# A change to a kernel

A Trainium2 kernel in raw Bass. Each change is traced through the code before it is run; then its result is given, and at the end why.

## The inputs

From the reference program:

~~~python
kernel_name = 'mk_hybrid_d2_jaxref_r8_9fb59e'
~~~

The reference program's inputs, by name, type and shape:

~~~text
L0_attn_a_x: float32 [8, 512, 128]
L0_attn_a_Wq: float32 [128, 128]
L0_attn_a_bq: float32 [128]
L0_attn_a_Wk: float32 [128, 128]
L0_attn_a_bk: float32 [128]
L0_attn_a_Wv: float32 [128, 128]
L0_attn_a_bv: float32 [128]
L0_attn_b_Wq: float32 [128, 128]
L0_attn_b_bq: float32 [128]
L0_attn_b_Wk: float32 [128, 128]
L0_attn_b_bk: float32 [128]
L0_attn_b_Wv: float32 [128, 128]
L0_attn_b_bv: float32 [128]
L0_attn_b_Wo: float32 [128, 128]
L0_attn_b_bo: float32 [128]
L0_attn_b_rel_table: float32 [255, 8]
L0_ffn_fast_b: float32 [16, 16]
L0_ffn_w_fc: float32 [512, 128]
L0_ffn_w_proj: float32 [128, 512]
L0_ffn_u: float32 [512, 16]
L0_ffn_v: float32 [16, 128]
L0_ffn_gate: float32 []
L1_attn_a_Wq: float32 [64, 64]
L1_attn_a_Wk: float32 [64, 64]
L1_attn_a_Wv: float32 [64, 64]
L1_attn_a_Wo: float32 [128, 64]
L1_attn_a_bo: float32 [128]
L1_attn_b_w_in: float32 [384, 128]
L1_attn_b_b_in: float32 [384]
L1_attn_b_w_out: float32 [128, 128]
L1_attn_b_b_out: float32 [128]
L1_ffn_W_base: float32 [128, 128]
L1_ffn_b_base: float32 [128]
L1_ffn_W_enc: float32 [8, 128, 32]
L1_ffn_b_enc: float32 [8, 32]
L1_ffn_W_dec: float32 [8, 32, 128]
L1_ffn_b_dec: float32 [8, 128]
L1_ffn_W_down: float32 [8, 128, 64]
L1_ffn_b_down: float32 [8, 64]
L1_ffn_W_up: float32 [8, 64, 128]
L1_ffn_b_up: float32 [8, 128]
L1_ffn_connected_idx: int32 [8]
~~~

## The kernel

This version passes the check below. Parts that the changes do not touch are left out, as marked.

~~~python
from contextlib import ExitStack
import concourse.bass as bass
from concourse import mybir
ALU = mybir.AluOpType
ACT = mybir.ActivationFunctionType
AX = mybir.AxisListType
F32 = mybir.dt.float32
BF16 = mybir.dt.bfloat16
I32 = mybir.dt.int32
P = 128
B, T, E = 8, 512, 128
NT = T // P
H = 16
HG, HPG = 4, 4
HT = T // 2
QU = 4
NU = HG * 2 * QU
COLS = HPG * HT // QU
POS, FULL, WINDOW = 0, 1, 2
DHEAD = (8, 4, 8)
A_UNITS = (((0, 0, 1), (1, 1, 2)), ((2, 0, 3),), ((3, 0, 4),))
RING = 3
HID = 512
FT = HID // P
RANK = 16
NA, AH, AR = 8, 32, 64
MAXLEN = 128
NREL = 2 * MAXLEN - 1
IB = 64
TAPS = 4
DELTAS = (192, 128, 64, 0, -64, -128)
RTL = 512
RWC = DELTAS[0] + TAPS - 1 + P + MAXLEN
ROWS = 64
SLOTS_Q = (0, 1, 2, 0, 1, 0)
SLOTS_K = (0, 0, 0, 1, 1, 2)
VC = 16
PREP_AT = 0
NEG = -1e30
EPS = 1e-5
PACK = AR + E + 1
PREP_SECTIONS = (
# ... lines 43 to 45 left out
SECTIONS = (
# ... lines 47 to 53 left out
OFF = {}
WCOLS = 0
# ... lines 56 to 58 left out
PREP_COLS = 0
# ... lines 60 to 62 left out
MISC = frozenset(("turnx", "a_v", "a_q", "a_k", "a_out", "proj_v", "proj_q", "proj_k", "spread", "weigh", "renorm", "unturn",
                  "outproj", "hidden", "ffn_out", "enc", "dec", "total", "down", "up"))
LAGS = {"norm_a": 1, "norm_b": 1, "norm_c": 1, "newton": 0.5, "normalise": 0.5, "turnx": 3, "rest": 0, "ffn_out": 4, "down": 3}
DVE_LINKS = {"norm_a": NT, "norm_b": NT, "norm_c": 4, "newton": 3, "rest": 1, "a_out": 1, "renorm": 1, "bias": 1, "pick": 1, "select": 1}
POOL_LINKS = {"rest": 1}
class Event:
    def __init__(self, kind, args, counts):
        self.kind, self.args, self.c = kind, args, counts
def banks_of(u):
    return 2 if u[0] == "mha" and u[1] != WINDOW else 1
class Section:
    def __init__(self, base, trips=1):
        self.base, self.trips, self.c, self.events, self.marks = dict(base), trips, {}, [], {}
        self.filled = []
    def add(self, kind, *args):
        c = self.c
        if kind == "shift":
            c["banks"] = c.get("banks", 0) + banks_of(args)
        for k, n in ((kind, 1), ("misc", int(kind in MISC)), ("dve", DVE_LINKS.get(kind, 0)),
                     ("pool", POOL_LINKS.get(kind, 0))):
            if n:
                c[k] = c.get(k, 0) + n
        self.events.append(Event(kind, args, dict(c)))
    def after(self):
        return {k: self.base.get(k, 0) + self.trips * self.c.get(k, 0) for k in set(self.base) | set(self.c)}
def norm_events(x):
    return [("norm_a", x), ("norm_b",), ("norm_c",)] + [("newton", i) for i in range(3)] + [("normalise", x)]
def head_events(b):
    ffn = [*norm_events("xa"), ("turnx", "xnT")]
    ffn += [("hidden", t) for t in range(FT)] + [("ffn_out", "xa")]
    norm = [*norm_events("xa"), ("turnx", "xnT0")]
    first = [("load", b), *norm_events("xin"), ("turnx", "xnT"),
             ("a_v",), ("a_q",), ("a_k",)]
    return first, ffn + norm + proj_events(POS) + [("repeat", 0), ("spread", 0, 0), ("spread", 0, 1)]
def proj_events(a):
    return [("proj_q", a), ("proj_k", a), ("rest", a), ("proj_v", a), ("middle", a), ("low", a)]
def out_events(a, src, dst):
    return [("bias", a, src, dst), ("unturn", a), ("outproj", a, dst)]
def routed_events(x):
    ev = [*norm_events(x), ("turnx", "xnT")]
    ev += [("enc", 0), ("enc", 1)] + [("dec", n) for n in range(NA)] + [("total",)]
    ev += [("pick", n) for n in range(1, 9)] + [("select", n) for n in range(NA - 1)] + [("selected",), ("down",), ("up", x)]
    return ev
def mid1_events():
    ev = out_events(POS, "xa", "xb") + [*norm_events("xb"), ("turnx", "xnT")]
    ev += [("hidden", t) for t in range(FT)] + [("ffn_out", "xb")]
    return ev + [*norm_events("xb"), ("turnx", "xnT")] + proj_events(FULL)
def mid2_events():
    ev = out_events(FULL, "xb", "xc") + routed_events("xc")
    return ev + [*norm_events("xc"), ("turnx", "xnT")] + proj_events(WINDOW)
def tail_events(b):
    return out_events(WINDOW, "xc", "xout"), routed_events("xout") + [("store", b)]
def lag(e):
    if e == ("norm_a", "xin"):
        return 6
    return LAGS.get(e[0], 3 if e[0] in MISC else 0.3)
def pipeline(sec, units, light):
    steps = len(units) + 4 if units else 0
    due = {}
    for lo, hi, events in light:
        total, at, slot = sum(lag(e) for e in events[1:]), 0, 0
        for m, e in enumerate(events):
            at += lag(e) if m else 0
            slot = max(slot, int(3 * lo + 3 * (hi - lo) * at / max(total, 1)))
            if e[0] not in MISC:
                slot += (2 - slot) % 3
            due.setdefault(slot, []).append(e)
    last = max([steps - 1] + [k // 3 for k in due])
    marks = sec.marks
    for k in range(last + 1):
        if k < len(units):
            u = units[k]
            need = 0
            if u[0] == "a":
                need = marks["a_k"]
            elif u[1] == POS and u[2] % QU == 0:
                need = marks["spread", u[2] // QU]
            m = len(sec.filled)
            sec.filled.append(((sec.filled[-1][0] if m else 0) + banks_of(u), banks_of(u)))
            if m >= RING:
                before = sec.filled[m - RING]
            else:
                before = (m + 1 - RING, 1) if sec.base else None
            sec.add("scores", *u, before, need)
        for e in due.get(3 * k, []):
            add_light(sec, e)
        if 0 <= k - 2 < len(units):
            sec.add("shift", *units[k - 2])
            marks[units[k - 2]] = sec.c["banks"]
        heavy = []
        if 0 <= k - 3 < len(units) and units[k - 3][0] == "mha":
            _, a, u = units[k - 3]
            if u % QU == QU - 1:
                heavy.append(("weigh", a, u // QU, marks[units[k - 3]]))
        if 0 <= k - 4 < len(units) and units[k - 4][0] == "mha":
            _, a, u = units[k - 4]
            if u % (2 * QU) == 2 * QU - 1:
                heavy.append(("renorm", a, u // (2 * QU)))
        if k < len(units) and units[k][0] == "mha" and units[k][1] == POS:
            u = units[k][2]
            nxt = u // QU + 1
            if nxt < 2 * HG and u % QU in (0, 1):
                heavy.append(("spread", nxt, u % QU))
                if u % QU == 1 and nxt % 2 == 1 and nxt + 1 < 2 * HG:
                    heavy.append(("repeat", nxt // 2 + 1))
        for e in due.get(3 * k + 1, []):
            add_light(sec, e)
        if 0 <= k - 1 < len(units):
            sec.add("turn", *units[k - 1])
        for e in heavy + due.get(3 * k + 2, []):
            add_light(sec, e)
def add_light(sec, e):
    if e[0] == "norm_a":
        e = e + (sec.marks.get("x", 0),)
    if e[0] == "a_out":
        e = e + (sec.marks[("a", next(i for i, segs in enumerate(A_UNITS) for s in segs if s[0] == e[1]))],)
    if e[0] == "store":
        e = e + (sec.marks["x"],)
    if e[0] in ("rest", "pick"):
        e = e + (sec.marks["proj_k" if e[0] == "rest" else "total"],)
    sec.add(*e)
    if e[0] in ("a_out", "outproj", "ffn_out", "up"):
        sec.marks["x"] = sec.c["misc"]
    if e[0] in ("a_k", "proj_k", "total"):
        sec.marks[e[0]] = sec.c["misc"]
    if e[0] == "spread":
        sec.marks["spread", e[1]] = sec.c["misc"]
def plan():
    mha = [[("mha", a, u) for u in range(NU)] for a in range(3)]
    single = [("a", i) for i in range(len(A_UNITS))]
    outs = [("a_out", t) for t in range(NT)]
    def iteration(sec, tail, head, nxt):
        light = []
        units = list(mha[FULL])
        if head is not None:
            first, rest = head_events(head)
            units = units[:8] + single + units[8:]
            light += [(0, 7, first), (11, 13, outs), (14, len(units) - 2, rest)]
        full_done = len(units) + 4
        if nxt:
            units += mha[POS] + mha[WINDOW]
            pos_done = len(units) - NU + 4
            mid2_to = pos_done - 6
        else:
            mid2_to = full_done + 30
        if tail is not None:
            outs_, rest = tail_events(tail)
            light.append((full_done - 2, full_done, outs_))
        light.append((full_done + 1, mid2_to, mid2_events()))
        if nxt:
            mid1_to = pos_done + 16 if tail is not None else len(units)
            light.append((pos_done, mid1_to, mid1_events()))
            if tail is not None:
                light.append((mid1_to + 1, len(units) + 2, rest))
        pipeline(sec, units, light)
        if not nxt:
            pipeline(sec, mha[WINDOW], [(0, 20, rest)])
    sections = []
    sec = Section({})
    first, rest = head_events(0)
    for e in first:
        add_light(sec, e)
    pipeline(sec, single, [(5, 6, outs), (7, 8, rest)])
    pipeline(sec, mha[POS], [])
    for e in mid1_events():
        add_light(sec, e)
    iteration(sec, None, 1, True)
    sections.append(sec)
    sec = Section(sec.after(), trips=B - 2)
    iteration(sec, 0, 2, True)
    sections.append(sec)
    sec = Section(sec.after())
    iteration(sec, B - 2, None, False)
    for part in tail_events(B - 1):
        for e in part:
            add_light(sec, e)
    sections.append(sec)
    return sections
def build(nc: bass.Bass, x: bass.AP, packed: bass.AP, cidx: bass.AP, out: bass.AP):
    relpad = nc.dram_tensor("relpad_scratch", (8, RTL), F32, kind="Internal").ap()
    sections = plan()
    with ExitStack() as ctx:
        def sb(name, shape, dt=F32):
            return ctx.enter_context(nc.sbuf_tensor(name, shape, dt))
        def sem(name):
            return ctx.enter_context(nc.semaphore(name))
        W = sb("W", [P, WCOLS])
        PT = sb("PT", [P, 2, NT * HPG * HT])
        PREP = PT[:, :, :].rearrange("p u n -> p (u n)")[:, 0:PREP_COLS]
        TERN = PT[:, :, :].rearrange("p u n -> p (u n)")[:, PREP_COLS:PREP_COLS + 5 * HID].rearrange(
            "p (n i) -> p n i", n=5)
        relrow = PT[:, :, :].rearrange("p u n -> p (u n)")[0:8, PREP_COLS + 5 * HID:PREP_COLS + 5 * HID + RTL]
        def w(name, rows=P):
            o, n = OFF[name]
            return W[0:rows, o:o + n] if o < WCOLS else PREP[0:rows, o - WCOLS:o - WCOLS + n]
# ... lines 258 to 273 left out
        X = {n: sb(n, [P, NT, E]) for n in ("xin", "xa", "xb", "xc", "xout")}
# ... lines 275 to 283 left out
        QF = sb("QF", [P, T])
        KF = sb("KF", [P, T])
        Q3 = sb("Q3", [P, 3, T], BF16)
        K3 = sb("K3", [P, 3, T], BF16)
        VA = sb("VA", [P, NT, E + 2])
        QOs = [sb(f"QO{i}", [P, H, T], BF16) for i in range(2)]
        KOs = [sb(f"KO{i}", [P, H, T], BF16) for i in range(2)]
        VO = [sb(f"VO{a}", [P, NT, H, VC]) for a in range(3)]
        WR = sb("WR", [P, HPG, 16, 8])
        QH = sb("QH", [P, 2, HPG, HT])
        MX = sb("MX", [P, RING, COLS], BF16)
        NM = sb("NM", [P, RING, 2])
        DG = sb("DG", [P, RING, 2, P], BF16)
        OS = sb("OS", [P, T])
        rec = sb("rec", [P, NT, HPG])
        AN = [sb(f"AN{a}", [P, NT, E]) for a in range(3)]
        ATT = sb("ATT", [E, T])
        Qrest, Krest = ATT, xn[:, :, :].rearrange("p t e -> p (t e)")
        arec = sb("arec", [P, 1])
        HB = sb("HB", [P, FT, T])
        EH, DF = HB[:, 0:2, :], HB[:, 2:4, :]
        PTA = HB[:, 0:len(A_UNITS), :]
        sq = sb("sq", [P, T], BF16)
        MID = sb("MID", [P, T])
        SEL = sb("SEL", [P, 2, PACK])
        LP = sb("LP", [P, NA])
        ch = sb("ch", [P, 8, NA])
        SB = ctx.enter_context(nc.psum_tensor("SB", [P, RING, 1024], F32))
        TB = ctx.enter_context(nc.psum_tensor("TB", [P, 1024], BF16))
        MB = ctx.enter_context(nc.psum_tensor("MB", [P, 512], F32))
# ... lines 314 to 325 left out
        misc_filled = sem("misc_filled")
        misc_read = sem("misc_read")
# ... lines 328 to 341 left out
        adapter_ready = sem("adapter_ready")
        class Walk:
            def __init__(self, sec, trip):
                self.sec, self.trip = sec, trip
            def n(self, ev, kind, back=0, times=1, before=0):
                return self.upto(ev.c.get(kind, 0) - back, kind, times, before)
            def upto(self, local, kind, times=1, before=0):
                v = (self.sec.base.get(kind, 0) + local) * times + before
                if self.trip is None:
                    return v
                assert v > 0, kind
                return self.trip * (self.sec.c[kind] * times) + v
            def ring(self, ev, kind, size):
                assert self.trip is None or self.sec.c[kind] % size == 0, (kind, self.sec.c[kind])
                return (self.sec.base.get(kind, 0) + ev.c[kind] - 1) % size
            def batch(self, b):
                return b if self.trip is None else self.trip + b
        def walk(eng, handlers):
            for sec in sections:
                if sec.trips == 1:
                    go = Walk(sec, None)
                    for ev in sec.events:
                        if ev.kind in handlers:
                            handlers[ev.kind](go, ev, *ev.args)
                else:
                    with eng.Fori(0, sec.trips) as trip:
                        go = Walk(sec, trip)
                        for ev in sec.events:
                            if ev.kind in handlers:
                                handlers[ev.kind](go, ev, *ev.args)
        def wait(eng, semaphore, value):
            if not isinstance(value, int) or value > 0:
                eng.wait_ge(semaphore, value)
        def unit(a, u):
            hg, hf, q = u // (2 * QU), u // QU % 2, u % QU
            if a == POS:
                h0, nh, i0, ni = HPG * hg, HPG, HT * hf + IB * q, IB
            elif a == FULL:
                h0, nh, i0, ni = HPG * hg + q, 1, HT * hf, HT
            else:
                h0, nh, i0, ni = HPG * hg + 2 * (q // 2), 2, HT * hf + P * (q % 2), P
            if a == WINDOW:
                t = i0 // P
                return h0, nh, i0, ni, {s: t - 1 + s for s in range(2) if t - 1 + s >= 0}
            return h0, nh, i0, ni, {s: s for s in range(NT)}
        def slot(r, nh=1):
            return SB[:, r, :].rearrange("p (t h i) -> p t h i", t=NT, h=nh)
        def pt(half):
            return PT[:, half % 2, :].rearrange("p (t h i) -> p t h i", t=NT, h=HPG)
        def operand(a, tensors):
            r0 = ROWS if a == FULL else 0
            return tensors[1 if a == WINDOW else 0], r0
        block = ctx.enter_context(nc.Block())
        @block.sync
        def _(sp):
# ... lines 397 to 407 left out
            sp.wait_ge(prep_pool, 2)
            for s, part in enumerate(SLOTS_K):
                sp.dma_start(relclip_c[8 * s:8 * s + 8, :], relparts[:, part, :]).then_inc(clip_loaded, 16)
            def rows_of(ap):
                return ap.rearrange("o (t p) e -> p (o t) e", p=P)
            def load(go, ev, b):
                wait(sp, misc_read, go.n(ev, "misc"))
                src = x[b:b + 1] if go.trip is None else x[bass.ds(go.batch(b), 1), :, :]
                sp.dma_start(X["xin"][:, :, :], rows_of(src)).then_inc(x_loaded, 16)
            def place(a, part, slots, tensors, src):
                dst, r0 = operand(a, tensors)
                d = DHEAD[a]
                for s in range(6):
                    if slots[s] == part:
                        r = r0 + d * s
                        sp.dma_start(dst[r:r + d, :, :], src[0:d * H, part, :]).then_inc(operands_in, 16)
            def proj_q(go, ev, a):
                wait(sp, misc_read, go.n(ev, "misc"))
                place(a, 0, SLOTS_Q, QOs, Q3)
            def proj_k(go, ev, a):
                wait(sp, misc_read, go.n(ev, "misc"))
                place(a, 0, SLOTS_K, KOs, K3)
            def middle(go, ev, a):
                wait(sp, q_parts, go.n(ev, "middle", times=2, before=-1))
                place(a, 1, SLOTS_Q, QOs, Q3)
                wait(sp, k_parts, go.n(ev, "middle", times=2, before=-1))
                place(a, 1, SLOTS_K, KOs, K3)
            def low(go, ev, a):
                wait(sp, q_parts, go.n(ev, "low", times=2))
                place(a, 2, SLOTS_Q, QOs, Q3)
                wait(sp, k_parts, go.n(ev, "low", times=2))
                place(a, 2, SLOTS_K, KOs, K3)
            def store(go, ev, b, mark):
                wait(sp, misc_read, go.upto(mark, "misc"))
                dst = out[b:b + 1] if go.trip is None else out[bass.ds(go.batch(b), 1), :, :]
                sp.dma_start(rows_of(dst), X["xout"][:, :, :]).then_inc(stored, 16)
            walk(sp, {"load": load, "proj_q": proj_q, "proj_k": proj_k, "middle": middle, "low": low, "store": store})
            sp.wait_ge(stored, 16 * B + 16)
        @block.gpsimd
        def _(pool):
# ... lines 448 to 477 left out
            pool.tensor_copy(relclip[:, :, :], relclip_c[:, :].unsqueeze(2).broadcast_to([ROWS, 2, P])
                             ).then_inc(prep_pool, 1)
            def rest(go, ev, a, mark):
                k = slice(0, DHEAD[a] * H)
                pool.wait_ge(misc_read, go.upto(mark, "misc"))
                pool.tensor_tensor(Krest[k, :], KF[k, :], K3[k, 0, :], ALU.subtract).then_inc(pool_step, 1)
            def middle(go, ev, a):
                k = slice(0, DHEAD[a] * H)
                pool.tensor_tensor(K3[k, 1, :], KF[k, :], K3[k, 0, :], ALU.subtract).then_inc(k_parts, 1)
            def low(go, ev, a):
                k = slice(0, DHEAD[a] * H)
                pool.wait_ge(pool_step, go.n(ev, "pool"))
                pool.wait_ge(k_parts, go.n(ev, "low", times=2, before=-1))
                pool.tensor_tensor(K3[k, 2, :], Krest[k, :], K3[k, 1, :], ALU.subtract).then_inc(k_parts, 1)
            def repeat(go, ev, hg):
                pool.wait_ge(misc_filled, go.n(ev, "misc"))
                pool.tensor_tensor(
                    WR[:, :, :, :],
                    w("wqn0")[:, 32 * hg:32 * hg + 32].rearrange("p (h d) -> p h d", h=HPG).unsqueeze(2)
                    .broadcast_to([P, HPG, 16, 8]),
                    ones_f[:, :].rearrange("p (a d) -> p a d", a=16).unsqueeze(1).broadcast_to([P, HPG, 16, 8]),
                    ALU.mult).then_inc(wq_repeated, 1)
            def hidden(go, ev, t):
                pool.wait_ge(misc_read, go.n(ev, "misc"))
                pool.tensor_tensor(HB[:, t, :], HB[:, t, :], HB[:, t, :], ALU.mult).then_inc(squared, 1)
            walk(pool, {"rest": rest, "middle": middle, "low": low, "repeat": repeat, "hidden": hidden})
        @block.tensor
        def _(pe):
# ... lines 506 to 521 left out
            def take(go, ev):
                wait(pe, misc_read, go.n(ev, "misc", back=1))
            def scores(go, ev, what, *args):
                r = go.ring(ev, "scores", RING)
                before = args[-2]
                if before:
                    pe.wait_ge(probs_ready, go.upto(before[0] + 1 - before[1], "banks"))
                if args[-1]:
                    wait(pe, misc_read, go.upto(args[-1], "misc"))
                if what == "a":
                    first = True
                    for it, c0, n in A_UNITS[args[0]]:
                        for j in range(n):
                            pe.matmul(SB[:, r, P * (c0 + j):P * (c0 + j) + P], KF[:, P * j:P * j + P],
                                      QF[:, P * it:P * it + P], start=first, stop=False, skip_group_check=True)
                            first = False
                        c = P * (c0 + n - 1)
                        ins = pe.matmul(SB[:, r, c:c + P], ident_b[:, :], masks[:, 1, :], start=False, stop=False,
                                        skip_group_check=True)
                    ins.then_inc(scores_ready, 1)
# ... lines 542 to 544 left out
                if u == 0:
                    pe.wait_ge(operands_in, go.n(ev, "low", times=12 * 16))
                qo, r0 = operand(a, QOs)
                ko, _ = operand(a, KOs)
                sc = slot(r, nh)
                begun = set()
                for s, jt in tiles.items():
                    pe_bank = s * COLS // 512
                    if pe_bank == 1 and pe_bank not in begun and before and before[1] == 2:
                        pe.wait_ge(probs_ready, go.upto(before[0], "banks"))
                    for h in range(nh):
                        ins = pe.matmul(sc[:, s, h, :], ko[r0:r0 + ROWS, h0 + h, P * jt:P * jt + P],
                                        qo[r0:r0 + ROWS, h0 + h, i0:i0 + ni], start=pe_bank not in begun, stop=False,
                                        skip_group_check=True)
                        begun.add(pe_bank)
                    if a == POS:
                        dl = i0 - P * jt
                        if dl in DELTAS:
                            il = i0 % HT
                            for c in range(TAPS):
                                y = DELTAS[0] + TAPS - 1 - dl - c
                                ins = pe.matmul(sc[:, s, :, c:IB:TAPS], relwin[:, y:y + P],
                                                QH[:, u // QU % 2, :, il + c:il + IB:TAPS],
                                                start=False, stop=False, skip_group_check=True)
                        else:
                            ins = pe.matmul(sc[:, s, :, :], relclip[:, 0 if dl > 0 else 1, :],
                                            qo[0:ROWS, h0:h0 + nh, i0:i0 + ni],
                                            start=False, stop=False, skip_group_check=True)
                    if a == WINDOW:
                        ins = pe.matmul(sc[:, s, :, :], ident_b[:, :], masks[:, s:s + 1, :].broadcast_to([P, nh, P]),
                                        start=False, stop=False, skip_group_check=True)
                ins.then_inc(scores_ready, 1)
            def turn(go, ev, what, *args):
                r = go.ring(ev, "turn", RING)
                pe.wait_ge(colmax_ready, go.n(ev, "turn"))
                wait(pe, rowmax_ready, go.n(ev, "turn", back=1))
                for q in range(len(A_UNITS[args[0]]) if what == "a" else 2):
                    ins = pe.transpose(TB[:, P * q:P * q + P], MX[:, r, P * q:P * q + P], ident_b[:, :])
                ins.then_inc(colmax_turned, 1)
            def shift(go, ev, what, *args):
                r = go.ring(ev, "shift", RING)
                pe.wait_ge(shift_ready, go.n(ev, "shift"))
                if what == "a":
                    for n_, (it, c0, n) in enumerate(A_UNITS[args[0]]):
                        ins = pe.matmul(SB[:, r, P * c0:P * (c0 + n)], ones_b[:, :],
                                        DG[:, r, n_:n_ + 1, :].broadcast_to([P, n, P]), start=False, stop=True,
                                        skip_group_check=True)
                    ins.then_inc(scores_shifted, 1)
# ... lines 593 to 595 left out
                for s in range(tiles[0], tiles[-1] + 1, 2):
                    n = min(2, tiles[-1] + 1 - s)
                    pe.matmul(SB[:, r, COLS * s:COLS * (s + n)], ones_b[:, :], row.broadcast_to([P, n, COLS]),
                              start=False, stop=True, skip_group_check=True).then_inc(scores_shifted, 1)
            def a_v(go, ev):
                take(go, ev)
                for t in range(NT):
                    ins = pe.matmul(MB[:, P * t:P * t + P], xnT["xnT"][:, P * t:P * t + P], w("wv_a"), start=True, stop=True)
                ins.then_inc(misc_filled, 1)
            def a_q(go, ev):
                take(go, ev)
                pe.matmul(MB[:, :], w("wq_a"), xnT["xnT"][:, :], start=True, stop=True).then_inc(misc_filled, 1)
            def a_k(go, ev):
                take(go, ev)
                pe.matmul(MB[:, :], w("wk_a"), xnT["xnT"][:, :], start=True, stop=True).then_inc(misc_filled, 1)
            def a_out(go, ev, it, mark):
                take(go, ev)
                pe.wait_ge(probs_ready, go.upto(mark, "banks"))
                ui, c0, n = next((i, s[1], s[2]) for i, segs in enumerate(A_UNITS) for s in segs if s[0] == it)
                for j in range(n):
                    ins = pe.matmul(MB[:, 0:E + 2], PTA[:, ui, P * (c0 + j):P * (c0 + j) + P], VA[:, j, :],
                                    start=(j == 0), stop=(j == n - 1))
                ins.then_inc(misc_filled, 1)
            def source(a):
                return (xnT["xnT0"] if a == POS else xnT["xnT"]), (E if a != FULL else E // 2)
            def proj_q(go, ev, a):
                take(go, ev)
                src, ein = source(a)
                pe.matmul(MB[:, :], w(f"wq{a}", ein), src[0:ein, :], start=True, stop=True).then_inc(misc_filled, 1)
            def proj_k(go, ev, a):
                take(go, ev)
                src, ein = source(a)
                pe.matmul(MB[:, :], w(f"wk{a}", ein), src[0:ein, :], start=True, stop=True).then_inc(misc_filled, 1)
            def proj_v(go, ev, a):
                take(go, ev)
                src, ein = source(a)
                rows = DHEAD[a] * H
                for t in range(NT):
                    ins = pe.matmul(MB[:, rows * t:rows * t + rows], src[0:ein, P * t:P * t + P], w(f"wv{a}", ein),
                                    start=True, stop=True)
                ins.then_inc(misc_filled, 1)
            def spread(go, ev, half, pair):
                take(go, ev)
                pe.wait_ge(wq_repeated, go.n(ev, "repeat"))
                for n in range(2):
                    ins = pe.matmul(MB[:, HT * n:HT * n + HT], WR[:, 2 * pair + n, :, :].rearrange("p a d -> p (a d)"),
                                    xnT["xnT0"][:, HT * (half % 2):HT * (half % 2) + HT], start=True, stop=True)
                ins.then_inc(misc_filled, 1)
            def weigh(go, ev, a, half, mark):
                take(go, ev)
                pe.wait_ge(probs_ready, go.upto(mark, "banks"))
                pr, h0 = pt(half), HPG * (half // 2)
                if a == WINDOW:
                    parts = [(P * n, P, s, t - 1 + s, s == max(0, 1 - t), s == 1)
                             for n, t in enumerate((2 * (half % 2), 2 * (half % 2) + 1)) for s in range(max(0, 1 - t), 2)]
                else:
                    parts = [(0, HT, j, j, j == 0, j == NT - 1) for j in range(NT)]
# ... lines 653 to 656 left out
                ins.then_inc(misc_filled, 1)
            def renorm(go, ev, a, hg):
                take(go, ev)
                for t in range(NT):
                    ins = pe.transpose(MB[:, P * t:P * t + P], OS[:, P * t:P * t + P], idf)
                ins.then_inc(misc_filled, 1)
            def unturn(go, ev, a):
                take(go, ev)
                for t in range(NT):
                    ins = pe.transpose(MB[:, P * t:P * t + P], AN[a][:, t, :], idf)
                ins.then_inc(misc_filled, 1)
            def outproj(go, ev, a, dst):
                take(go, ev)
                for t in range(NT):
                    ins = pe.matmul(MB[:, E * t:E * t + E], ATT[:, P * t:P * t + P], w(f"wo{a}"), start=True, stop=True)
                ins.then_inc(misc_filled, 1)
            def turnx(go, ev, dst):
                take(go, ev)
                pe.wait_ge(normed, go.n(ev, "normalise"))
                for t in range(NT):
                    ins = pe.transpose(MB[:, P * t:P * t + P], xn[:, t, :], idf)
                ins.then_inc(misc_filled, 1)
            def hidden(go, ev, t):
                take(go, ev)
                pe.matmul(MB[:, :], Wfc[:, P * t:P * t + P], xnT["xnT"][:, :], start=True, stop=True
                          ).then_inc(misc_filled, 1)
            def ffn_out(go, ev, dst, *_):
                take(go, ev)
                pe.wait_ge(squared, go.n(ev, "hidden"))
                for t in range(NT):
                    for c in range(FT):
                        ins = pe.matmul(MB[:, E * t:E * t + E], HB[:, c, P * t:P * t + P], Wpr[:, c, :],
                                        start=(c == 0), stop=(c == FT - 1))
                ins.then_inc(misc_filled, 1)
            def enc(go, ev, c):
                take(go, ev)
                pe.matmul(MB[:, :], w("enc")[:, P * c:P * c + P], xnT["xnT"][:, :], start=True, stop=True
                          ).then_inc(misc_filled, 1)
            def dec(go, ev, n):
                take(go, ev)
                pe.matmul(MB[:, :], w("dec")[:, E * n:E * n + E], EH[:, n // 4, :], start=True, stop=True
                          ).then_inc(misc_filled, 1)
            def total(go, ev):
                take(go, ev)
                pe.wait_ge(loss_part, go.n(ev, "dec"))
                pe.matmul(MB[:, 0:NA], ones_f[:, :], LP[:, :], start=True, stop=True).then_inc(misc_filled, 1)
            def down(go, ev):
                take(go, ev)
                pe.wait_ge(adapter_ready, go.n(ev, "selected"))
                pe.matmul(MB[0:AR, :], SEL[:, (NA - 1) % 2, 0:AR], xnT["xnT"][:, :], start=True, stop=True
                          ).then_inc(misc_filled, 1)
            def up(go, ev, dst, *_):
                take(go, ev)
                for t in range(NT):
                    pe.matmul(MB[:, E * t:E * t + E], xnT["xnT"][:, P * t:P * t + P], w("w_base"), start=True, stop=False)
                    ins = pe.matmul(MB[:, E * t:E * t + E], MID[:, P * t:P * t + P], SEL[:, (NA - 1) % 2, AR:AR + E],
                                    start=False, stop=True)
                ins.then_inc(misc_filled, 1)
            walk(pe, {"scores": scores, "turn": turn, "shift": shift, "a_v": a_v, "a_q": a_q, "a_k": a_k, "a_out": a_out,
                      "proj_q": proj_q, "proj_k": proj_k, "proj_v": proj_v, "spread": spread, "weigh": weigh,
                      "renorm": renorm, "unturn": unturn, "outproj": outproj, "turnx": turnx, "hidden": hidden,
                      "ffn_out": ffn_out, "enc": enc, "dec": dec, "total": total, "down": down, "up": up})
        @block.scalar
        def _(act):
            act.wait_ge(w_loaded, 16 * 5)
            act.wait_ge(prep_pool, 3)
            def shift(go, ev, what, *args):
                r = go.ring(ev, "shift", RING)
                if what == "a":
                    act.wait_ge(scores_shifted, go.n(ev, "banks"))
                    cols = P * sum(n for _, _, n in A_UNITS[args[0]])
                    act.activation(PTA[:, args[0], 0:cols], SB[:, r, 0:cols], ACT.Exp, scale=float(E) ** -0.5
                                   ).then_inc(probs_ready, 1)
                    return
                a, u = args
                h0, nh, i0, ni, tiles = unit(a, u)
                lo, hi = min(tiles), max(tiles) + 1
                il, hl = i0 % HT, h0 % HPG
                banks = banks_of((what, a, u))
                parts = [(lo, hi)] if a != FULL else [(0, 2), (2, 4)]
                for n, (lo, hi) in enumerate(parts):
                    act.wait_ge(scores_shifted, go.n(ev, "banks", back=len(parts) - 1 - n))
                    act.activation(pt(u // QU)[:, lo:hi, hl:hl + nh, il:il + ni], slot(r, nh)[:, lo:hi, :, :], ACT.Exp,
                                   scale=8.0 ** -0.5).then_inc(probs_ready, banks // len(parts))
            def copy_out(go, ev, dst, src, func=ACT.Copy, **kw):
                act.wait_ge(misc_filled, go.n(ev, "misc"))
                act.activation(dst, src, func, **kw).then_inc(misc_read, 1)
            def a_q(go, ev):
                copy_out(go, ev, QF[:, :], MB[:, :], ACT.Identity, bias=w("bq_a"))
            def a_k(go, ev):
                copy_out(go, ev, KF[:, :], MB[:, :], ACT.Identity, bias=w("bk_a"))
            def both(go, ev, full, high, a, bias):
                rows = DHEAD[a] * H
                bias = w(bias) if a != FULL else zero_col[0:rows, :]
                act.wait_ge(misc_filled, go.n(ev, "misc"))
                act.activation(full[0:rows, :], MB[0:rows, :], ACT.Identity, bias=bias)
                act.activation(high[0:rows, 0, :], MB[0:rows, :], ACT.Identity, bias=bias).then_inc(misc_read, 1)
            def proj_q(go, ev, a):
                both(go, ev, QF, Q3, a, f"bq{a}")
            def proj_k(go, ev, a):
                both(go, ev, KF, K3, a, f"bk{a}")
            def weigh(go, ev, a, half, mark):
                copy_out(go, ev, OS[:, HT * (half % 2):HT * (half % 2) + HT], MB[:, 0:HT])
            def unturn(go, ev, a):
                copy_out(go, ev, ATT[:, :], MB[:, :])
            def turnx(go, ev, dst):
                copy_out(go, ev, xnT[dst][:, :], MB[:, :])
            def hidden(go, ev, t):
                copy_out(go, ev, HB[:, t, :], MB[:, :], ACT.Relu)
            def enc(go, ev, c):
                copy_out(go, ev, EH[:, c, :], MB[:, :], ACT.Relu, bias=w("b_enc")[:, c:c + 1])
            def dec(go, ev, n):
                act.wait_ge(misc_read, go.n(ev, "misc"))
                wait(act, loss_part, go.n(ev, "dec", back=1))
                act.activation(sq[:, :], DF[:, n % 2, :], ACT.Square, accum_out=LP[:, n:n + 1]).then_inc(loss_part, 1)
            def down(go, ev):
                copy_out(go, ev, MID[0:AR, :], MB[0:AR, :], ACT.Relu, bias=SEL[0:AR, (NA - 1) % 2, PACK - 1:PACK])
            walk(act, {"shift": shift, "a_q": a_q, "a_k": a_k, "proj_q": proj_q, "proj_k": proj_k, "weigh": weigh,
                       "unturn": unturn, "turnx": turnx, "hidden": hidden, "enc": enc, "dec": dec, "down": down})
        @block.vector
        def _(dve):
            dve.wait_ge(w_loaded, 16 * 5)
            steps = [0]
            def done(ins):
                steps[0] += 1
                ins.then_inc(prep_step, 1)
            def plink(ins):
                done(ins)
                dve.wait_ge(prep_step, steps[0])
            dve.tensor_copy(ident_b[:, :], w("ident"))
            done(dve.tensor_scalar(negident_b[:, :], w("ident"), -1.0, None, ALU.mult))
# ... lines 788 to 790 left out
            plink(dve.tensor_scalar(wrap[:, :], cidx_f[:, :], 0.0, float(NA), ALU.is_lt, ALU.mult))
            plink(dve.tensor_tensor(cidx_f[:, :], cidx_f[:, :], wrap[:, :], ALU.add))
            plink(dve.tensor_scalar(cidx_f[:, :], cidx_f[:, :], 0.0, float(NA - 1), ALU.max, ALU.min))
            def ternary(src, dst, blocks, width, at):
                mag = TERN[:, 3, :].rearrange("p (t i) -> p t i", t=blocks)
                low = TERN[:, 4, :].rearrange("p (t i) -> p t i", t=blocks)
# ... lines 797 to 822 left out
            dve.wait_ge(prep_pe, 4)
            dve.wait_ge(prep_step, steps[0])
            dve.scalar_tensor_tensor(out=Wfc[:, :], in0=SB[:, 2, 512:1024], scalar=w("gate"), in1=Wfc[:, :],
                                     op0=ALU.mult, op1=ALU.add).then_inc(prep_dve, 1)
            def step(ins):
                ins.then_inc(dve_step, 1)
            def settle(go, ev, back=0):
                wait(dve, dve_step, go.n(ev, "dve", back=back))
            def filled(go, ev):
                dve.wait_ge(misc_filled, go.n(ev, "misc"))
            def scores(go, ev, what, *args):
                r = go.ring(ev, "scores", RING)
                dve.wait_ge(scores_ready, go.n(ev, "scores"))
                if what == "a":
                    segs = [(P * i, SB[:, r, P * c0:P * (c0 + n)], n, P) for i, (_, c0, n) in enumerate(A_UNITS[args[0]])]
# ... lines 838 to 846 left out
                ins.then_inc(colmax_ready, 1)
            def turn(go, ev, what, *args):
                r = go.ring(ev, "turn", RING)
                q = len(A_UNITS[args[0]]) if what == "a" else 2
                dve.wait_ge(colmax_turned, go.n(ev, "turn"))
                dve.tensor_reduce(NM[:, r, 0:q], TB[:, 0:P * q].rearrange("p (q j) -> p q j", q=q), AX.X, ALU.max
                                  ).then_inc(rowmax_ready, 1)
                dve.wait_ge(rowmax_ready, go.n(ev, "turn"))
                for i in range(q):
                    ins = dve.tensor_scalar(DG[:, r, i, :], negident_b[:, :], NM[:, r, i:i + 1], None, ALU.mult)
                ins.then_inc(shift_ready, 1)
            def norm_a(go, ev, src, mark):
                if src == "xin":
                    dve.wait_ge(x_loaded, go.n(ev, "load", times=16))
                else:
                    dve.wait_ge(misc_read, go.upto(mark, "misc"))
                for t in range(NT):
                    step(dve.bn_stats(stats[:, t, :], X[src][:, t, :]))
            def norm_b(go, ev):
                settle(go, ev, NT)
                dve.tensor_copy(fence[:, :], w("ident")[:, 0:1])
                for t in range(NT):
                    step(dve.bn_aggr(mv[:, t, :], stats[:, t, :]))
            def norm_c(go, ev):
                settle(go, ev, 4)
                step(dve.tensor_scalar(nhvar[:, :], mv[:, :, 1], EPS, -0.5, ALU.add, ALU.mult))
                step(dve.tensor_scalar(var[:, :], mv[:, :, 1], EPS, None, ALU.add))
                settle(go, ev, 2)
                step(dve.tensor_scalar(rs[0][:, :].bitcast(I32), var[:, :].bitcast(I32), 1, None, ALU.logical_shift_right))
                settle(go, ev, 1)
                step(dve.tensor_scalar(rs[1][:, :].bitcast(I32), rs[0][:, :].bitcast(I32), -1.0, float(0x5F3759DF),
                                       ALU.mult, ALU.add))
            def newton(go, ev, it):
                old, new = rs[(it + 1) % 2], rs[it % 2]
                settle(go, ev, 3)
                step(dve.tensor_tensor(nt[0][:, :], old[:, :], old[:, :], ALU.mult))
                settle(go, ev, 2)
                step(dve.tensor_tensor(nt[1][:, :], nt[0][:, :], nhvar[:, :], ALU.mult))
                settle(go, ev, 1)
                step(dve.scalar_tensor_tensor(out=new[:, :], in0=nt[1][:, :], scalar=1.5, in1=old[:, :],
                                              op0=ALU.add, op1=ALU.mult))
            def normalise(go, ev, src):
                settle(go, ev)
                wait(dve, k_parts, go.n(ev, "low", times=2))
                for t in range(NT):
                    ins = dve.tensor_scalar(xn[:, t, :], X[src][:, t, :], mv[:, t, 0:1], rs[0][:, t:t + 1],
                                            ALU.subtract, ALU.mult)
                ins.then_inc(normed, 1)
            def rest(go, ev, a, mark):
                q = slice(0, DHEAD[a] * H)
                dve.wait_ge(misc_read, go.upto(mark, "misc"))
                step(dve.tensor_tensor(Qrest[q, :], QF[q, :], Q3[q, 0, :], ALU.subtract))
            def middle(go, ev, a):
                q = slice(0, DHEAD[a] * H)
                dve.tensor_tensor(Q3[q, 1, :], QF[q, :], Q3[q, 0, :], ALU.subtract).then_inc(q_parts, 1)
            def low(go, ev, a):
                q = slice(0, DHEAD[a] * H)
                settle(go, ev)
                dve.wait_ge(q_parts, go.n(ev, "low", times=2, before=-1))
                dve.tensor_tensor(Q3[q, 2, :], Qrest[q, :], Q3[q, 1, :], ALU.subtract).then_inc(q_parts, 1)
            def a_v(go, ev):
                filled(go, ev)
                dve.tensor_tensor(VA[:, :, 0:E], MB[:, :].rearrange("p (t e) -> p t e", t=NT),
                                  w("bv_a").unsqueeze(1).broadcast_to([P, NT, E]), ALU.add).then_inc(misc_read, 1)
            def a_out(go, ev, it, mark):
                filled(go, ev)
                step(dve.reciprocal(arec[:, :], MB[:, E:E + 1]))
                settle(go, ev)
                dve.scalar_tensor_tensor(out=X["xa"][:, it, :], in0=MB[:, 0:E], scalar=arec[:, :],
                                         in1=X["xin"][:, it, :], op0=ALU.mult, op1=ALU.add).then_inc(misc_read, 1)
            def proj_v(go, ev, a):
                filled(go, ev)
                d = DHEAD[a]
                src = MB[:, 0:NT * H * d].rearrange("p (t h d) -> p t h d", t=NT, h=H)
                if a == FULL:
                    ins = dve.tensor_copy(VO[a][:, :, :, 0:d], src)
                else:
                    bv = w(f"bv{a}").rearrange("p (h d) -> p h d", h=H).unsqueeze(1).broadcast_to([P, NT, H, d])
                    ins = dve.tensor_tensor(VO[a][:, :, :, 0:d], src, bv, ALU.add)
                ins.then_inc(misc_read, 1)
            def spread(go, ev, half, pair):
                filled(go, ev)
                for n in range(2):
                    h = HPG * (half // 2) + 2 * pair + n
                    ins = dve.scalar_tensor_tensor(out=QH[:, half % 2, 2 * pair + n, :].rearrange("p (k i) -> p k i", i=IB),
                                                   in0=MB[:, HT * n:HT * n + HT].rearrange("p (k i) -> p k i", i=IB),
                                                   scalar=w("bqr0")[:, h:h + 1],
                                                   in1=w("onehot").unsqueeze(1).broadcast_to([P, HT // IB, IB]),
                                                   op0=ALU.add, op1=ALU.mult)
                ins.then_inc(misc_read, 1)
            def renorm(go, ev, a, hg):
                filled(go, ev)
                d = DHEAD[a]
                src = MB[:, :].rearrange("p (t h c) -> p t h c", t=NT, h=HPG)
                step(dve.reciprocal(rec[:, :, :], src[:, :, :, 8]))
                settle(go, ev)
                dve.tensor_tensor(AN[a][:, :, HPG * d * hg:HPG * d * (hg + 1)].rearrange("p t (h d) -> p t h d", h=HPG),
                                  src[:, :, :, 0:d], rec[:, :, :].unsqueeze(3).broadcast_to([P, NT, HPG, d]), ALU.mult
                                  ).then_inc(misc_read, 1)
            def bias(go, ev, a, src, dst):
                if dst == "xout":
                    wait(dve, stored, go.n(ev, "store", times=16, before=16))
                step(dve.tensor_tensor(X[dst][:, :, :], X[src][:, :, :], w(f"bo{a}").unsqueeze(1).broadcast_to([P, NT, E]),
                                       ALU.add))
            def add(go, ev, dst):
                filled(go, ev)
                dve.tensor_tensor(X[dst][:, :, :], X[dst][:, :, :], MB[:, :].rearrange("p (t e) -> p t e", t=NT), ALU.add
                                  ).then_inc(misc_read, 1)
            def outproj(go, ev, a, dst):
                settle(go, ev)
                add(go, ev, dst)
            def ffn_out(go, ev, dst):
                add(go, ev, dst)
            def dec(go, ev, n):
                filled(go, ev)
                wait(dve, loss_part, go.n(ev, "dec", back=2))
                dve.scalar_tensor_tensor(out=DF[:, n % 2, :], in0=MB[:, :], scalar=w("b_dec")[:, n:n + 1],
                                         in1=xnT["xnT"][:, :], op0=ALU.add, op1=ALU.subtract).then_inc(misc_read, 1)
            loss, least, later, first_, hot, picked, cid, hot2 = (ch[:, i, :] for i in range(8))
            def total(go, ev):
                filled(go, ev)
                dve.tensor_copy(loss, MB[:, 0:NA]).then_inc(misc_read, 1)
            def pick(go, ev, n, mark):
                if n == 1:
                    dve.wait_ge(misc_read, go.upto(mark, "misc"))
                    step(dve.tensor_reduce(least[:, 0:1], loss, AX.X, ALU.min))
                    return
# ... lines 974 to 989 left out
            def select(go, ev, n):
                settle(go, ev, 1)
                if n == 0:
                    step(dve.tensor_scalar(SEL[:, 0, :], packs[:, 0, :], hot2[:, 0:1], None, ALU.mult))
                else:
                    step(dve.scalar_tensor_tensor(out=SEL[:, n % 2, :], in0=packs[:, n, :], scalar=hot2[:, n:n + 1],
                                                  in1=SEL[:, (n - 1) % 2, :], op0=ALU.mult, op1=ALU.add))
            def selected(go, ev):
                settle(go, ev)
                n = NA - 1
                dve.scalar_tensor_tensor(out=SEL[:, n % 2, :], in0=packs[:, n, :], scalar=hot2[:, n:n + 1],
                                         in1=SEL[:, (n - 1) % 2, :], op0=ALU.mult, op1=ALU.add).then_inc(adapter_ready, 1)
            def up(go, ev, dst):
                add(go, ev, dst)
            walk(dve, {"scores": scores, "turn": turn, "norm_a": norm_a, "norm_b": norm_b, "norm_c": norm_c,
# ... lines 1005 to 1008 left out
def layout(i):
# ... lines 1010 to 1047 left out
    s["bqr0"] = np.tile(heads[0][3].reshape(H, 8).T, (16, 1))
# ... lines 1049 to 1068 left out
def kernel(**inputs):
# ... lines 1070 to 1079 left out
    args = [nc.dram_tensor(n, a.shape, mybir.dt.from_np(a.dtype), kind="ExternalInput").ap() for n, a in arrays.items()]
    args.append(nc.dram_tensor("out_dram", (B, T, E), F32, kind="ExternalOutput").ap())
# ... lines 1082 to 1085 left out
~~~

## The check

Each version is built for the chip and then run in the instruction-level simulator with its race detector on. The run must end, and the outputs must be finite and agree with the reference within bounds. A version can fail by a data race, a semaphore race, a deadlock, NaN or inf, wrong values, a read of memory that it has not written, or a refusal by the build. The simulator fills memory that was never written with NaN and refuses most reads of bytes that still belong to an earlier tile.

## Change 1, to the kernel above

~~~diff
--- before.py
+++ after.py
@@ -116,39 +116,68 @@
     if e == ("norm_a", "xin"):
         return 6
     return LAGS.get(e[0], 3 if e[0] in MISC else 0.3)
+UNIT_TIME = {"scores": (2.6, 0.85, 0.3), "turn": (0.1, 0.1, 0.1), "shift": (0.43, 0.43, 0.21)}
+MISC_TIME = {"turnx": 0.43, "unturn": 0.43, "renorm": 0.43, "total": 0.1, "outproj": 0.85, "ffn_out": 1.7, "weigh": 1.7, "up": 1.4}
+READ_TIME = 0.9
+PATIENCE = 5
+class Gaps:
+    def __init__(self, sec, light):
+        self.sec, self.idle, self.queue = sec, READ_TIME, []
+        for lo, hi, events in light:
+            total, at = sum(lag(e) for e in events[1:]), 0
+            for m, e in enumerate(events):
+                at += lag(e) if m else 0
+                self.queue.append((3 * lo + 3 * (hi - lo) * at / max(total, 1), e))
+        self.ready = 0
+    def work(self, kind, u):
+        self.sec.add(kind, *u)
+        self.idle += UNIT_TIME[kind][u[1] if u[0] == "mha" else WINDOW]
+    def put(self, e):
+        add_light(self.sec, e)
+        if e[0] in MISC:
+            self.idle = 0
+    def need(self, mark):
+        while mark not in self.sec.marks:
+            self.put(self.queue.pop(0)[1])
+        return self.sec.marks[mark]
+    def fill(self, gap, hold=False):
+        while self.queue and self.queue[0][0] <= gap:
+            due, e = self.queue[0]
+            if e[0] in MISC:
+                if hold or self.idle < READ_TIME and gap - due < PATIENCE:
+                    return
+                if e[0] in ("turnx", "down") and gap < self.ready + 3:
+                    return
+            else:
+                if gap % 3 != 2:
+                    return
+                self.ready = gap
+            self.queue.pop(0)
+            self.put(e)
 def pipeline(sec, units, light):
     steps = len(units) + 4 if units else 0
-    due = {}
-    for lo, hi, events in light:
-        total, at, slot = sum(lag(e) for e in events[1:]), 0, 0
-        for m, e in enumerate(events):
-            at += lag(e) if m else 0
-            slot = max(slot, int(3 * lo + 3 * (hi - lo) * at / max(total, 1)))
-            if e[0] not in MISC:
-                slot += (2 - slot) % 3
-            due.setdefault(slot, []).append(e)
-    last = max([steps - 1] + [k // 3 for k in due])
+    gaps = Gaps(sec, light)
     marks = sec.marks
-    for k in range(last + 1):
+    k = -1
+    while k + 1 < steps or gaps.queue:
+        k += 1
         if k < len(units):
             u = units[k]
             need = 0
             if u[0] == "a":
-                need = marks["a_k"]
+                need = gaps.need("a_k")
             elif u[1] == POS and u[2] % QU == 0:
-                need = marks["spread", u[2] // QU]
+                need = gaps.need(("spread", u[2] // QU))
+            elif u[1:] == (WINDOW, 0):
+                gaps.need(("low", WINDOW))
             m = len(sec.filled)
             sec.filled.append(((sec.filled[-1][0] if m else 0) + banks_of(u), banks_of(u)))
             if m >= RING:
                 before = sec.filled[m - RING]
             else:
                 before = (m + 1 - RING, 1) if sec.base else None
-            sec.add("scores", *u, before, need)
-        for e in due.get(3 * k, []):
-            add_light(sec, e)
-        if 0 <= k - 2 < len(units):
-            sec.add("shift", *units[k - 2])
-            marks[units[k - 2]] = sec.c["banks"]
+            gaps.work("scores", (*u, before, need))
+        gaps.fill(3 * k)
         heavy = []
         if 0 <= k - 3 < len(units) and units[k - 3][0] == "mha":
             _, a, u = units[k - 3]
@@ -165,12 +194,15 @@
                 heavy.append(("spread", nxt, u % QU))
                 if u % QU == 1 and nxt % 2 == 1 and nxt + 1 < 2 * HG:
                     heavy.append(("repeat", nxt // 2 + 1))
-        for e in due.get(3 * k + 1, []):
-            add_light(sec, e)
+        if 0 <= k - 2 < len(units):
+            gaps.work("shift", units[k - 2])
+            marks[units[k - 2]] = sec.c["banks"]
+        gaps.fill(3 * k + 1, hold=bool(heavy))
         if 0 <= k - 1 < len(units):
-            sec.add("turn", *units[k - 1])
-        for e in heavy + due.get(3 * k + 2, []):
-            add_light(sec, e)
+            gaps.work("turn", units[k - 1])
+        for e in heavy:
+            gaps.put(e)
+        gaps.fill(3 * k + 2)
 def add_light(sec, e):
     if e[0] == "norm_a":
         e = e + (sec.marks.get("x", 0),)
@@ -187,6 +219,8 @@
         sec.marks[e[0]] = sec.c["misc"]
     if e[0] == "spread":
         sec.marks["spread", e[1]] = sec.c["misc"]
+    if e[0] == "low":
+        sec.marks["low", e[1]] = sec.c["low"]
 def plan():
     mha = [[("mha", a, u) for u in range(NU)] for a in range(3)]
     single = [("a", i) for i in range(len(A_UNITS))]
~~~

### Trace

1. The hunks, in the diff's order.
 - `UNIT_TIME`, `MISC_TIME`, `READ_TIME`, `PATIENCE` and class `Gaps`: a FIFO of light events with due times. It replaces the `due` dictionary and touches no buffer directly.
 - `pipeline` body: the loop now runs `while k + 1 < steps or gaps.queue`. Marks are fetched through `gaps.need`, `scores`/`shift`/`turn` are added through `gaps.work`, and light events are placed by `gaps.fill`.
 - `heavy` block: the list is built before `shift` is added, and the gap at 3k+1 is held when `heavy` is non-empty.
 - `add_light`: records `marks["low", a]`.
 - No tensor, shape, PSUM bank or semaphore is added. What changes is the event order that all five engines walk.

2. Does the loop end, and is the queue emptied? A misc event is refused only for `hold`, for low `idle` while `gap - due < PATIENCE`, or for `turnx`/`down` within three gaps of `ready`. Other events go at every gap with remainder 2. Each refusal expires as `gap` grows, so the queue drains before `pipeline` returns. `MISC_TIME` is not read in the printed lines. This closes.

3. Are marks present for the moved heavy events? `weigh` at k uses `marks[units[k - 3]]`, set by the `shift` added at k-1. Building `heavy` before this trip's `shift` changes nothing there. `a_out` needs the shift mark of its "a" unit. In `iteration` those units sit at k = 8, 9, 10 and shift at k = 10, 11, 12. The outs are due at 33, 35, 37, 39, and the shift at k = 12 precedes gap 37. These are in time.

4. Is spread 0 placed before the first POS unit when a head is present? The units are 35 up to POS, which starts at k = 35, with first gap 105. `rest` spans 42 to 99, so the last spread is due at 99. At gap 104 the lateness is 5, so patience lets it through. `low` is due near 91 and goes earlier. Both spreads and the POS operands therefore precede POS. This holds even if `need` returned an old mark.

5. `need` tests only `while mark not in self.sec.marks`. Can a mark be old? In `plan`, the first section adds `first` of batch 0 by `add_light`, including `("a_k",)`, and `add_light` executes `sec.marks[e[0]] = sec.c["misc"]`. The same `sec` is then passed to `iteration(sec, None, 1, True)`. So `"a_k"` is already in `marks` when batch 1's "a" units are scheduled, and `need("a_k")` pops nothing. Safety in section 0 depends on `fill` having placed the new `a_k` before k = 8.

6. Due times for `first` of batch 1 over (0, 7). The lags after `load` are norm_a 6, norm_b 1, norm_c 1, newton 3 × 0.5, normalise 0.5, turnx 3, a_v 3, a_q 3, a_k 3, a total of 22. The scale is 21/22.
 - Dues: load 0, norm_a 5.73, norm_b 6.68, norm_c 7.64, newton 8.11 to 9.07, normalise 9.55, turnx 12.41, a_v 15.27, a_q 18.14, a_k 21.

7. The gaps by hand. Units 0 to 7 are FULL, with times 0.85 for scores, 0.43 for shift and 0.1 for turn.
 - Gap 2: load. Gap 8: norm_a, norm_b, norm_c. Gap 11: the three newtons and normalise, so ready = 11.
 - Gap 13: turnx is refused, as 13 < 14. Gap 14: turnx goes and idle = 0.
 - k = 5: scores give 0.85, and at gap 15 a_v is not due. Shift gives 1.28, so at gap 16 a_v goes and idle = 0.
 - Gap 17: a_q is not due. k = 6: at gap 18, 18.14 > 18, still not due.
 - k = 6 has `units[3]` with u % 4 == 3, so `heavy` holds `weigh` and gap 19 is held. `weigh` is then put and idle = 0. At gap 20 idle is 0 and lateness 1.86, so a_q is refused.
 - k = 7: scores give 0.85, below 0.9, and at gap 21 lateness is 2.86: refused. Shift gives 1.28; `heavy` is empty; at gap 22 a_q goes and idle = 0. a_k has lateness 1: refused.
 - Gap 23: idle is 0.1 and lateness 2: refused.
 - k = 8: `units[8]` is `("a", 0)`, so its scores are added now, with batch 0's `a_k` mark. a_k follows only at gap 26.

8. What does PE do there? The order is the a_q matmul, `turn` of unit 6, then `scores` of ("a", 0), which reads `KF[:, P * j:P * j + P]` and `QF[:, P * it:P * it + P]`. Batch 1's QF is written by ACT in `copy_out(go, ev, QF[:, :], MB[:, :], ...)`, which starts once the a_q matmul has raised `misc_filled` and raises `misc_read` on completion. Is there a PE wait covering that?
 - `wait(pe, misc_read, go.upto(args[-1], "misc"))` uses the old batch-0 count, already passed.
 - `take` of a_q waits with back=1, so only for the misc event before a_q.
 - The ring wait on `probs_ready` covers unit 5, whose ACT `shift` precedes the a_q copy in the event list (before gap 22).
 - `turn` waits on `colmax_ready` of unit 6 and `rowmax_ready` of unit 5, both raised by DVE, whose work there does not wait for the a_q copy.
 So nothing orders ACT's write of QF before PE's read. The Trainium skill says engines run in parallel and synchronise only through semaphores, and unsynchronised access to the same memory is a hazard. This is a race on QF.

9. And KF? The later a_k matmul follows these scores on PE, so ACT's KF write comes after the read through `misc_filled`. KF is therefore ordered but holds an older projection, giving finite wrong scores for unit ("a", 0) of batch 1. That is a second consequence, seen only at output comparison.

10. The other sections: section 1 starts with empty `marks`, so `need("a_k")` pops the queue and each trip is correct there. `("low", WINDOW)` first appears within section 0's iteration, so its pop also works. In the last section the first pipeline drains mid2 before WINDOW begins. These places hold.

11. Some lines of `scores` and `weigh` are left out, but the "a" branch of PE `scores` is printed up to its increment. The forecast rests on it: in section 0, PE reads QF with no wait for ACT's a_q copy of batch 1. That is unordered on every schedule and is met during the run, before wrong outputs from the stale KF could be compared. A data race is expected first.

Verdict before the run: it fails with a data race (chance of passing: 4 in 100).

### Result

The version failed with a data race.

~~~text
RaceCondition: Single-core race (core 0)
WRITE(QF) without proper synchronization with prior op READ(QF) which is PE instruction #1397, but this WRITE is only synchronized with PE instructions through #1394.
Prior Instruction I-2238 :  PE Matmult wait:S[misc_read]>=4 out=[dt.float32@SB_set+1024:[[3072, 128], [1, 128]]] in=[dt.float32@QF_set:[[512, 128], [1, 128]], dt.float32@KF_set:[[512, 128], [1, 128]]] start_tensor_calc=True stop_tensor_calc=False tile_size=(128, 128) tile_position=(0, 0) 
Current Instruction I-9955 : ACT Activation wait:S[misc_filled]>=62 out=[dt.float32@QF_set:[[512, 128], [1, 512]]] in=[dt.float32@MB_set:[[512, 128], [1, 512]], dt.float32@W_set+512:[[5936, 128], [1, 1]], 1, 0] func=ActivationFunctionType.Identity  update:S[misc_read]++1
~~~

## Trying a fix

Steps 5, 7 and 8 found it: I-2238 (PE #1397) waits `misc_read` >= 4, batch 0's `a_k` mark; I-9955, waiting `misc_filled` >= 62, is batch 1's `a_q` copy into QF. `need` must pop events still queued for its mark, including spread's second pair.

~~~diff
--- before.py
+++ after.py
@@ -138,5 +138,6 @@
             self.idle = 0
     def need(self, mark):
-        while mark not in self.sec.marks:
+        key = mark if isinstance(mark, tuple) else (mark,)
+        while any(e[:len(key)] == key for _, e in self.queue):
             self.put(self.queue.pop(0)[1])
         return self.sec.marks[mark]
~~~

Batch 1's `a_k` is now placed before `scores` of ("a", 0), whose wait then covers the QF and KF copies. ("spread", 0) matches both pairs, and ("low", WINDOW) only mid2's event. Each wait still refers to earlier events, so no deadlock follows. Popping in order never takes an `a_out` before its shift. The remaining risk is another ordering fault of the new schedule that this race hid; the printed reuses of QF, PT, ATT and Q3 look ordered. Chance of passing: 86 in 100.

The patched version passed the check.

By the code of `need`, scores of `("a", 0)` now follow batch 1's `a_k`; the run shows the race gone and met no second fault. The patched version was not run on a chip. The patch cures the fault, since the wait now counts both copies. It gives up only the freedom to issue those events after the scores. The match on both spread pairs was not tested alone, so its need is not proven.

## Why change 1 failed

The deciding rule comes from `add_light` and `upto`: the `a_k` mark is a count of misc events, so a wait on it covers only the copies counted when it was recorded. A mark's presence does not show that this batch's producer was issued. Before the change, a_k fell in slot 21, ahead of the k = 8 scores, and refreshed the mark. A chip would be harmed too: QF may be old or new, and KF is old for that unit.

The trace in hindsight. The forecast was right. Step 5 decided it with "`need` tests only", and step 7 placed a_q at gap 22 and a_k at gap 26 around the k = 8 scores; a recount gives the same gaps. Step 9's stale KF is a second fault: I-2238 already read it, but the run stopped at the race before any output was compared; the patched version lacks it, since a_k is issued before those scores. Step 9 rightly stops at `("a", 0)`: a_k at gap 26 sets the mark again in `add_light`, so the k = 9 scores carry the new count and wait for the a_k copy. Step 4's count puts both spreads before POS without help from `need`. Left-out lines of `scores` did not matter, as step 11 says.

To carry over. When a rescheduler forces a producer in only if its mark is absent, check whether the marks dictionary is shared by several batches: an old mark satisfies the test and supplies a wait count already passed.
